# A change to a kernel

A Trainium2 kernel in raw Bass. Each change is traced through the code before it is run; then its result is given, and at the end why.

## The inputs

From the reference program:

~~~python
kernel_name = 'mk_flamingo_gated_d1_seqx_r8_3b777a'
~~~

The reference program's inputs, by name, type and shape:

~~~text
x: float32 [4, 256, 128]
ctx_2048: float32 [4, 256, 256]
mask_BxS2_fk1: float32 [4, 256]
g_xattn: float32 [1]
g_ffn: float32 [1]
L0_xattn_W_src: float32 [256, 256]
L0_xattn_b_src: float32 [256]
L0_xattn_W_tgt: float32 [128, 128]
L0_xattn_b_tgt: float32 [128]
L0_xattn_W_out: float32 [128, 256]
L0_xattn_b_out: float32 [128]
L0_ffn_router_w: float32 [128, 8]
L0_ffn_router_b: float32 [8]
L0_ffn_w1: float32 [8, 128, 1024]
L0_ffn_b1: float32 [8, 1024]
L0_ffn_w2: float32 [8, 512, 128]
L0_ffn_b2: float32 [8, 128]
~~~

## The kernel

This version passes the check below.

~~~python
import concourse.bass as bass
from concourse import mybir
from contextlib import ExitStack
B, S, D, F = 4, 256, 128, 256
H, HD = 8, 16
HP = 32
G, HG = 2, 4
P = 128
N = B * S
NT = N // P
E, HID = 8, 512
ROUTED = NT + E - 1
HC = HID // P
PAY = D + 1
EPS = 1e-5
MASKED = -2.0 ** 100
NOWHERE = 4 * N
A_WK, A_BQK, A_MASK, A_GATES, A_END = 0, 512, 516, 524, 526
B_ID, B_WQ, B_RW, B_RB, B_TRI, B_THR, B_PRI, B_ROW, B_TILE, B_TROW = 0, 128, 384, 392, 400, 528, 592, 600, 616, 736
B_END = 751
C_WV, C_WOX, C_WOA, C_BV, C_BO, C_END = 0, 256, 384, 512, 640, 768
assert B_TROW + ROUTED == B_END
def build(nc, x, ctxT, mask3, pack_a, pack_b, pack_c, w1, b1, w2, b2, out):
    f32, f32r, bf16, i32 = mybir.dt.float32, mybir.dt.float32r, mybir.dt.bfloat16, mybir.dt.int32
    ALU, ACT, AX = mybir.AluOpType, mybir.ActivationFunctionType, mybir.AxisListType
    ds = bass.ds
    slots = nc.dram_tensor("slots", (E * N + P, PAY), f32).ap()
    x1_dram = nc.dram_tensor("x1_dram", (N, D), f32).ap()
    with ExitStack() as ctx:
        def sb(name, shape, dt=f32):
            return ctx.enter_context(nc.sbuf_tensor(name, shape, dt))
        def sem(name):
            return ctx.enter_context(nc.semaphore(name))
        b_sb = sb("b_sb", [P, B_END])
        ident = b_sb[:, B_ID:B_ID + P]
        wq_sb = b_sb[:, B_WQ:B_WQ + G * P]
        rw_sb, rb_sb = b_sb[:, B_RW:B_RW + E], b_sb[:, B_RB:B_RB + E]
        c_sb = sb("c_sb", [P, C_END])
        wv_sb = c_sb[:, C_WV:C_WV + 2 * D].rearrange("p (f d) -> p f d", f=2)
        wox_sb, woa_sb = c_sb[:, C_WOX:C_WOX + D], c_sb[:, C_WOA:C_WOA + D]
        bv_sb, bo_sb = c_sb[:, C_BV:C_BV + D], c_sb[:, C_BO:C_BO + D]
        m_sb = sb("m_sb", [3, N + 2 * P + 2])
        mask3_sb, clear3_sb = m_sb[:, 0:N], m_sb[:, N + 2 * P:N + 2 * P + 2]
        sel3_sb = m_sb[:, N:N + 2 * P].rearrange("a (s p) -> a s p", s=2)
        maskcol_sb = sb("maskcol_sb", [P, NT])
        tg = sb("tg", [P, 2])
        warm = sb("warm", [1, 2])
        w1_sb = sb("w1_sb", [P, E * 2 * HID])
        w2_sb = sb("w2_sb", [P, E * HC * D])
        b2_sb = sb("b2_sb", [P, E * D])
        tri_bf = sb("tri_bf", [P, P], bf16)
        ones_bf = sb("ones_bf", [P, P], bf16)
        ones_f = sb("ones_f", [P, E])
        half_neg = sb("half_neg", [P, NT])
        stats = sb("stats", [P, NT, 6])
        mv = sb("mv", [P, NT, 2])
        veps = sb("veps", [P, NT])
        rstd = sb("rstd", [P, NT])
        stats2 = sb("stats2", [P, NT, 6])
        mv2 = sb("mv2", [P, NT, 2])
        veps2 = sb("veps2", [P, NT])
        rstd2 = sb("rstd2", [P, NT])
        xnT = sb("xnT", [P, N])
        k1 = sb("k1", [P, G, N])
        q1 = sb("q1", [P, G, N])
        k1r = sb("k1r", [P, G, N], f32r)
        q1r = sb("q1r", [P, G, N], f32r)
        vpad = sb("vpad", [P, NT, H, HP])
        negmax = sb("negmax", [P, 2, G, 2, P])
        q2 = sb("q2", [P, 2, G, S])
        x1 = sb("x1", [P, NT, D])
        qbd = sb("qbd", [P, 2, G, HG, S])
        probs = sb("probs", [P, G, 2, HG, S])
        o_sb = sb("o_sb", [P, G * S])
        rec = sb("rec", [P, 4, HG])
        attn = sb("attn", [P, 2, G, HG * HD])
        attnT = sb("attnT", [P, S])
        bot = sb("bot", [P, D])
        pay = sb("pay", [P, NT, PAY])
        xn2T = sb("xn2T", [P, S])
        xb = sb("xb", [P, NT, D])
        early = sb("early", [P, E * 2 * HID])
        b1_sb = early
        taken = [0]
        def carve(*shape):
            n = 1
            for d in shape:
                n *= d
            v = early[:, taken[0]:taken[0] + n]
            taken[0] += n
            return v.rearrange("p (a b) -> p a b", a=shape[0]) if len(shape) == 2 else v
        ctx_sb, maskkq, xn, x_sb = carve(2, N), carve(2, N), carve(NT, D), carve(NT, D)
        bmv, a_sb = carve(NT, D), carve(A_END)
        wk_sb = a_sb[:, A_WK:A_WK + 2 * G * P].rearrange("p (f o) -> p f o", f=2)
        bqk_sb = a_sb[:, A_BQK:A_BQK + 2 * G].rearrange("p (s g) -> p s g", s=2)
        assert taken[0] <= E * 2 * HID
        mask3b = probs[0:3, 0, 0, :, :].rearrange("p a b -> p (a b)")
        mask3t = q2[0:3, :, :, :].rearrange("p a b c -> p (a b c)")
        gsb, asb = k1[:, 0, :].rearrange("p (a b) -> p a b", a=2), k1[:, 1, :].rearrange("p (a b) -> p a b", a=2)
        sg, u = q1[:, 0, :].rearrange("p (a b) -> p a b", a=2), q1[:, 1, :].rearrange("p (a b) -> p a b", a=2)
        gT = xb[:, :, :].rearrange("p t d -> p (t d)").rearrange("p (a b) -> p a b", a=2)
        lg = sb("lg", [P, 2, E])
        lmax = sb("lmax", [P, 2])
        hit = sb("hit", [P, 2, E])
        key = sb("key", [P, 2, E])
        kmax = sb("kmax", [P, 2])
        onehot = sb("onehot", [P, NT, E], bf16)
        before = sb("before", [P, NT + 1, E], bf16)
        over = sb("over", [P, E, E])
        ntile = sb("ntile", [P, E])
        ends = sb("ends", [P, E])
        place = sb("place", [P, 2, E])
        placed = sb("placed", [P, 2, E])
        posf = sb("posf", [P, 2])
        pos = sb("pos", [P, NT], i32)
        past = sb("past", [P, ROUTED, E])
        npast = sb("npast", [P, ROUTED])
        expert = sb("expert", [P, ROUTED], i32)
        skip = sb("skip", [P, E])
        skipped = sb("skipped", [P, ROUTED, E])
        rowsum = sb("rowsum", [P, ROUTED])
        rowplus = sb("rowplus", [P, ROUTED])
        first_row = sb("first_row", [P, ROUTED], i32)
        fill = sb("fill", [P, PAY])
        xs = sb("xs", [P, 2, PAY])
        ids = sb("ids", [P, ROUTED], i32)
        x1g = sb("x1g", [P, 2, D])
        xT = sb("xT", [P, 2, P])
        yb = sb("yb", [P, 2, D])
        res = sb("res", [P, 2, D])
        bank = [ctx.enter_context(nc.psum_tensor(f"bank{i}", [P, 512], f32)) for i in range(8)]
        x_in, ctx_in, mask_in, a_in, b_in, c_in = map(sem, "x_in ctx_in mask_in a_in b_in c_in".split())
        w1_in, w2_in, b1_in = map(sem, "w1_in w2_in b1_in".split())
        pool_set, chain, pchain, achain = map(sem, "pool_set dve_step pool_step act_step".split())
        mask3_rdy, mask_ps, mask_rdy, var_rdy, rstd_rdy, xn_rdy = map(
            sem, "mask3_rdy mask_ps mask_rdy var_rdy rstd_rdy xn_rdy".split())
        xnT_ps, xnT_rdy, kq_ps, kq_rdy, kqr_rdy, v_ps, v_rdy, bmv_rdy, tg_rdy, xb_rdy = map(
            sem, "xnT_ps xnT_rdy kq_ps kq_rdy kqr_rdy v_ps v_rdy bmv_rdy tg_rdy xb_rdy".split())
        s1_ps, max_rdy, mt_ps, q2_rdy, qbd_rdy, s2_ps, exp_rdy, av_ps, o_rdy = map(
            sem, "s1_ps max_rdy mt_ps q2_rdy qbd_rdy s2_ps exp_rdy av_ps o_rdy".split())
        sum_ps, attn_rdy, proj_ps, var2_rdy, rstd2_rdy, xn2_rdy, xn2T_ps, xn2T_rdy, lg_ps, lg_rdy, hot_rdy = map(
            sem, "sum_ps attn_rdy proj_ps var2_rdy rstd2_rdy xn2_rdy xn2T_ps xn2T_rdy lg_ps lg_rdy hot_rdy".split())
        rank_ps, pos_rdy, expert_rdy, row_rdy, filled, id_rdy, sent, b2t_rdy, x1_rdy, x1_out, maskcol_rdy, col_rdy = map(
            sem, "rank_ps pos_rdy expert_rdy row_rdy filled id_rdy sent b2t_rdy x1_rdy x1_out maskcol_rdy col_rdy".split())
        oT_ps, norm_rdy, aT_ps = map(sem, "oT_ps norm_rdy aT_ps".split())
        ids_rdy, yb_rdy = sem("ids_rdy"), sem("yb_rdy")
        x1g_in = [sem("x1g_in0"), sem("x1g_in1")]
        xs_in = [sem("xs_in0"), sem("xs_in1")]
        out_done = [sem("out_done0"), sem("out_done1")]
        xT_ps, xT_rdy, hg_ps, ha_ps, g_rdy, a_rdy, sg_rdy, u_rdy, gT_ps, gT_rdy, y_ps, fin_rdy = map(
            sem, "xT_ps xT_rdy hg_ps ha_ps g_rdy a_rdy sg_rdy u_rdy gT_ps gT_rdy y_ps fin_rdy".split())
        block = ctx.enter_context(nc.Block())
        first_steps, loop_steps, last_steps = range(-2, 3), 5, range(13, ROUTED + 1)
        def steps(eng, step):
            for s in first_steps:
                step(s, s % 2, s // 2)
            with eng.Fori(0, loop_steps) as it:
                step(it * 2 + 3, 1, it + 1)
                step(it * 2 + 4, 0, it + 2)
            for s in last_steps:
                step(s, s % 2, s // 2)
        def is_tile(i):
            return not isinstance(i, int) or 0 <= i < ROUTED
        def is_first(i):
            return isinstance(i, int) and i == 0
        def later(i, lag):
            return not isinstance(i, int) or i >= lag
        @block.sync
        def _(sp):
            sp.dma_start(x_sb, x.rearrange("(t p) d -> p t d", p=P)).then_inc(x_in, 16)
            for half in range(2):
                cols = slice(half * 512, half * 512 + 512)
                sp.dma_start(ctx_sb[:, :, cols], ctxT.rearrange("(f p) t -> p f t", p=P)[:, :, cols]).then_inc(ctx_in, 16)
            sp.dma_start(c_sb[:, :], pack_c).then_inc(c_in, 16)
            sp.dma_start(w1_sb[:, :].rearrange("p (e f) -> p e f", e=E), w1.rearrange("e p f -> p e f")).then_inc(w1_in, 16)
            sp.dma_start(w2_sb[:, :].rearrange("p (e c d) -> p e c d", e=E, c=HC),
                         w2.rearrange("e (c p) d -> p e c d", p=P)).then_inc(w2_in, 16)
            sp.wait_ge(v_rdy, NT)
            sp.wait_ge(kq_rdy, 8)
            sp.wait_ge(xb_rdy, 1)
            sp.dma_start(b1_sb[:, :], b1.rearrange("e f -> (e f)").partition_broadcast(P)).then_inc(b1_in, 16)
            sp.dma_start(b2_sb[:, :], b2.rearrange("e f -> (e f)").partition_broadcast(P)).then_inc(b1_in, 16)
            for b in range(B):
                sp.wait_ge(x1_rdy, b + 1)
                sp.dma_start(x1_dram[b * S:(b + 1) * S, :].rearrange("(t p) d -> p t d", p=P),
                             x1[:, 2 * b:2 * b + 2, :]).then_inc(x1_out, 16)
            sp.wait_ge(row_rdy, 1)
            sp.wait_ge(sent, 16 * NT)
            def load(i, par):
                r = sp.value_load(first_row[0:1, ds(i, 1)], min_val=0, max_val=E * N)
                if later(i, 2):
                    sp.wait_ge(xT_ps, i - 1)
                    sp.wait_ge(ids_rdy, i - 1)
                sp.dma_start(xs[:, par, :], slots[ds(r, P), :]).then_inc(xs_in[par], 16)
            load(0, 0)
            load(1, 1)
            def step(s, par, half):
                if is_tile(s + 2) and later(s, 0):
                    load(s + 2, par)
            steps(sp, step)
            for par in range(2):
                sp.wait_ge(out_done[par], 16 * ((ROUTED + 1 - par) // 2))
        @block.gpsimd
        def _(pool):
            nc.gpsimd.memset(ones_bf[:, :], 1.0).then_inc(pool_set, 1)
            nc.gpsimd.memset(half_neg[:, :], -0.5).then_inc(pool_set, 1)
            nc.gpsimd.memset(fill[:, 0:D], 0.0).then_inc(pool_set, 1)
            nc.gpsimd.iota(fill[:, D:PAY].bitcast(i32), pattern=[[0, 1]], base=NOWHERE,
                           channel_multiplier=0).then_inc(pool_set, 1)
            nc.gpsimd.iota(pay[:, :, D:PAY].bitcast(i32), pattern=[[P, NT], [0, 1]], base=0,
                           channel_multiplier=1).then_inc(id_rdy, 1)
            def inverse_roots(n0, n1, var, tmp, root, ready, value, done):
                pool.wait_ge(ready, value)
                nc.gpsimd.tensor_scalar(tmp[:, n0:n1], var[:, n0:n1, 1], EPS, None, ALU.add).then_inc(pchain, 1)
                pchained[0] += 1
                pool.wait_ge(pchain, pchained[0])
                nc.gpsimd.tensor_tensor(root[:, n0:n1], tmp[:, n0:n1], half_neg[:, n0:n1], ALU.pow).then_inc(done, 1)
            pchained = [0]
            pool.wait_ge(pool_set, 4)
            inverse_roots(0, NT, mv, veps, rstd, var_rdy, 1, rstd_rdy)
            nc.gpsimd.memset(negmax[:, :, :, :, :], 0.0).then_inc(pool_set, 1)
            nc.gpsimd.memset(vpad[:, :, :, HD:HD + 1], 1.0).then_inc(pool_set, 1)
            nc.gpsimd.memset(vpad[:, :, :, HD + 1:HP], 0.0).then_inc(pool_set, 1)
            nc.gpsimd.memset(qbd[:, :, :, :, :], 0.0).then_inc(pool_set, 1)
            nc.gpsimd.memset(before[:, 0, :], 0.0).then_inc(pool_set, 1)
            nc.gpsimd.memset(ones_f[:, :], 1.0).then_inc(pool_set, 1)
            pool.wait_ge(a_in, 16)
            nc.gpsimd.tensor_copy(maskcol_sb[:, :], a_sb[:, A_MASK:A_MASK + NT]).then_inc(maskcol_rdy, 1)
            pool.wait_ge(c_in, 16)
            pool.wait_ge(maskcol_rdy, 1)
            nc.gpsimd.tensor_tensor(bmv, bv_sb.unsqueeze(1).broadcast_to([P, NT, D]),
                                    maskcol_sb[:, :].unsqueeze(2).broadcast_to([P, NT, D]), ALU.mult).then_inc(bmv_rdy, 1)
            pool.wait_ge(tg_rdy, 1)
            nc.gpsimd.tensor_scalar(bot[:, :], bo_sb, tg[:, 0:1], None, ALU.mult).then_inc(pchain, 1)
            pchained[0] += 1
            pool.wait_ge(pchain, pchained[0])
            pool.wait_ge(x_in, 16)
            nc.gpsimd.tensor_tensor(xb[:, :, :], x_sb, bot[:, :].unsqueeze(1).broadcast_to([P, NT, D]), ALU.add).then_inc(xb_rdy, 1)
            pool.dma_start(slots.rearrange("(i p) d -> p i d", p=P),
                           fill[:, :].unsqueeze(1).broadcast_to([P, E * N // P + 1, PAY])).then_inc(filled, 16)
            pool.wait_ge(b_in, 16)
            nc.gpsimd.tensor_copy(tri_bf[:, :], b_sb[:, B_TRI:B_TRI + P]).then_inc(pool_set, 1)
            for b in range(B):
                inverse_roots(2 * b, 2 * b + 2, mv2, veps2, rstd2, var2_rdy, b + 1, rstd2_rdy)
                if b == 0:
                    pool.wait_ge(b1_in, 32)
                    nc.gpsimd.tensor_scalar(b2_sb[:, :], b2_sb[:, :], tg[:, 1:2], None, ALU.mult).then_inc(b2t_rdy, 1)
                    pool.wait_ge(filled, 16)
                    pool.wait_ge(id_rdy, 1)
                pool.wait_ge(pos_rdy, b + 1)
                for t in range(2 * b, 2 * b + 2):
                    pool.indirect_dma_start(out=slots, out_offset=bass.IndirectOffsetOnAxis(ap=pos[:, t:t + 1], axis=0),
                                            in_=pay[:, t, :], in_offset=None).then_inc(sent, 16)
            nc.gpsimd.memset(x1g[:, :, :], 0.0).then_inc(pchain, 1)
            pool.wait_ge(pchain, pchained[0] + 1)
            pool.wait_ge(x1_out, 16 * B)
            def step(s, par, half):
                i = s + 1
                if is_tile(i):
                    pool.wait_ge(xs_in[1 - par], 16 * (i // 2 + 1))
                    nc.gpsimd.tensor_copy(ids[:, i:i + 1], xs[:, 1 - par, D:PAY].bitcast(i32)).then_inc(ids_rdy, 1)
                    pool.wait_ge(ids_rdy, i + 1)
                    if later(i, 2):
                        pool.wait_ge(fin_rdy, i - 1)
                    pool.indirect_dma_start(out=x1g[:, 1 - par, :], out_offset=None, in_=x1_dram,
                                            in_offset=bass.IndirectOffsetOnAxis(ap=ids[:, i:i + 1], axis=0),
                                            bounds_check=N - 1, oob_is_err=False).then_inc(x1g_in[1 - par], 16)
                i = s - 1
                if is_tile(i):
                    pool.wait_ge(fin_rdy, i + 1)
                    pool.indirect_dma_start(out=out, out_offset=bass.IndirectOffsetOnAxis(ap=ids[:, i:i + 1], axis=0),
                                            in_=res[:, 1 - par, :], in_offset=None, bounds_check=N - 1,
                                            oob_is_err=False).then_inc(out_done[1 - par], 16)
            for s in range(-2, ROUTED + 1):
                step(s, s % 2, s // 2)
        @block.scalar
        def _(act):
            act.dma_start(m_sb[:, :], mask3).then_inc(mask_in, 16)
            act.dma_start(a_sb, pack_a).then_inc(a_in, 16)
            act.dma_start(b_sb[:, :], pack_b).then_inc(b_in, 16)
            act.wait_ge(pool_set, 1)
            nc.scalar.activation(warm[:, 0:1], ones_bf[0:1, 0:1], ACT.Exp).then_inc(achain, 1)
            for side in range(2):
                act.wait_ge(mask_ps, side + 1)
                for half in range(2):
                    nc.scalar.activation(maskkq[:, side, half * 512:half * 512 + 512], bank[4 + 2 * side + half][:, :],
                                         ACT.Copy).then_inc(mask_rdy, 1)
            for half in range(2):
                act.wait_ge(xnT_ps, half + 1)
                nc.scalar.activation(xnT[:, half * 512:half * 512 + 512], bank[half][:, :], ACT.Copy).then_inc(xnT_rdy, 1)
            act.wait_ge(a_in, 16)
            nc.scalar.activation(tg[:, :], a_sb[:, A_GATES:A_GATES + 2], ACT.Tanh).then_inc(tg_rdy, 1)
            for n, (side, g, half) in enumerate(BLOCKS):
                src, dst = ((k1, k1r), (q1, q1r))[side]
                act.wait_ge(kq_rdy, n + 1)
                nc.scalar.activation(dst[:, g, half * 512:half * 512 + 512], src[:, g, half * 512:half * 512 + 512],
                                     ACT.Copy).then_inc(kqr_rdy, 1)
            act.wait_ge(pool_set, 10)
            def spread_queries(b):
                act.wait_ge(q2_rdy, b + 1)
                if b >= 2:
                    act.wait_ge(s2_ps, 8 * (b - 1))
                for j in range(HG):
                    nc.scalar.activation(qbd[HP * j:HP * (j + 1), b % 2, :, j, :], q2[HP * j:HP * (j + 1), b % 2, :, :],
                                         ACT.Copy).then_inc(qbd_rdy, 1)
            def exponentials(b, g):
                if b >= 1:
                    act.wait_ge(av_ps, 2 * (b - 1) + g + 1)
                for n in range(4):
                    st, hf = n // 2, n % 2
                    m = 8 * b + 4 * g + n
                    act.wait_ge(s2_ps, m + 1)
                    nc.scalar.activation(probs[:, g, st, 2 * hf:2 * hf + 2, :].rearrange("p j t -> p (j t)"),
                                         bank[4 + m % 2][:, :], ACT.Exp, scale=HD ** -0.5).then_inc(exp_rdy, 1)
            for b in range(B + 1):
                if b < B:
                    spread_queries(b)
                    exponentials(b, 0)
                if b >= 1:
                    act.wait_ge(aT_ps, b)
                    if b >= 2:
                        act.wait_ge(proj_ps, b - 1)
                    nc.scalar.activation(attnT[:, :], bank[7][:, 0:S], ACT.Copy).then_inc(attn_rdy, 1)
                if b < B:
                    exponentials(b, 1)
                    act.wait_ge(av_ps, 2 * b + 2)
                    if b >= 1:
                        act.wait_ge(oT_ps, b)
                    nc.scalar.activation(o_sb[:, :], bank[6][:, :], ACT.Copy).then_inc(o_rdy, 1)
                if b == B - 1:
                    nc.scalar.activation(warm[:, 1:2], ones_bf[0:1, 0:1], ACT.Sigmoid).then_inc(achain, 1)
                if b >= 1:
                    act.wait_ge(xn2T_ps, b)
                    nc.scalar.activation(xn2T[:, :], bank[7][:, 256:512], ACT.Copy).then_inc(xn2T_rdy, 1)
            def step(s, par, half):
                i = s + 1
                if is_tile(i):
                    act.wait_ge(g_rdy, i + 1)
                    if later(i, 2):
                        act.wait_ge(u_rdy, i - 1)
                    nc.scalar.activation(sg[:, 1 - par, :], gsb[:, 1 - par, :], ACT.Sigmoid).then_inc(sg_rdy, 1)
                i = s + 2
                if is_tile(i):
                    act.wait_ge(xT_ps, i + 1)
                    if later(i, 2):
                        act.wait_ge(ha_ps, i - 1)
                    nc.scalar.activation(xT[:, par, :], bank[4][:, 0:P], ACT.Copy).then_inc(xT_rdy, 1)
                i = s
                if is_tile(i):
                    act.wait_ge(gT_ps, i + 1)
                    if later(i, 2):
                        act.wait_ge(y_ps, i - 1)
                    nc.scalar.activation(gT[:, par, :], bank[5][:, :], ACT.Copy).then_inc(gT_rdy, 1)
            steps(act, step)
        @block.vector
        def _(dve):
            linked = [0]
            def link(ins):
                ins.then_inc(chain, 1)
                linked[0] += 1
                dve.wait_ge(chain, linked[0])
            dve.wait_ge(mask_in, 16)
            link(nc.vector.tensor_scalar(mask3t[:, :], mask3_sb[:, :], 0.0, clear3_sb[:, 0:1], ALU.is_equal, ALU.mult))
            nc.vector.scalar_tensor_tensor(mask3b[:, :], mask3_sb[:, :], clear3_sb[:, 1:2], mask3t[:, :],
                                           ALU.mult, ALU.add).then_inc(mask3_rdy, 1)
            dve.wait_ge(x_in, 16)
            for t in range(NT):
                last = nc.vector.bn_stats(stats[:, t, :], x_sb[:, t, :])
                if t < NT - 1:
                    last.then_inc(chain, 1)
                    linked[0] += 1
            link(last)
            for t in range(NT):
                last = nc.vector.bn_aggr(mv[:, t, :], stats[:, t, :])
            last.then_inc(var_rdy, 1)
            dve.wait_ge(var_rdy, 1)
            dve.wait_ge(rstd_rdy, 1)
            for t in range(NT):
                nc.vector.tensor_scalar(xn[:, t, :], x_sb[:, t, :], mv[:, t, 0:1], rstd[:, t:t + 1],
                                        ALU.subtract, ALU.mult).then_inc(xn_rdy, 1)
            def keys_queries(n):
                side, g, half = BLOCKS[n]
                cols = slice(half * 512, half * 512 + 512)
                dve.wait_ge(kq_ps, n + 1)
                nc.vector.scalar_tensor_tensor((k1, q1)[side][:, g, cols], bank[KQ_BANK[n]][:, :],
                                               bqk_sb[:, 1 - side, g:g + 1], maskkq[:, side, cols],
                                               ALU.add, ALU.mult).then_inc(kq_rdy, 1)
            def values():
                dve.wait_ge(bmv_rdy, 1)
                for t in range(NT):
                    dve.wait_ge(v_ps, t // 4 + 1)
                    nc.vector.scalar_tensor_tensor(vpad[:, t, :, 0:HD],
                                                   bank[V_BANK[t // 4]][:, t % 4 * D:t % 4 * D + D].rearrange("p (h d) -> p h d", h=H),
                                                   maskcol_sb[:, t:t + 1], bmv[:, t, :].rearrange("p (h d) -> p h d", h=H),
                                                   ALU.mult, ALU.add).then_inc(v_rdy, 1)
            def maxima(b, g):
                if b >= 2 and g == 0:
                    dve.wait_ge(mt_ps, b - 1)
                for j in range(HG):
                    dve.wait_ge(s1_ps, (2 * b + g) * HG + j + 1)
                    nc.vector.tensor_reduce(negmax[:, b % 2, g, :, HP * j + HD], bank[j][:, :].rearrange("p (t s) -> p t s", t=2),
                                            AX.X, ALU.max, negate=True).then_inc(max_rdy, 1)
            def normalise(b):
                dve.wait_ge(oT_ps, b + 1)
                o = bank[7][:, :].rearrange("p (n j c) -> p n j c", n=4, j=HG)
                link(nc.vector.reciprocal(rec[:, :, :], o[:, :, :, HD]))
                if b >= 1:
                    dve.wait_ge(aT_ps, b)
                for g in range(G):
                    nc.vector.tensor_tensor(attn[:, :, g, :].rearrange("p t (j d) -> p t j d", j=HG),
                                            o[:, 2 * g:2 * g + 2, :, 0:HD],
                                            rec[:, 2 * g:2 * g + 2, :].unsqueeze(3).broadcast_to([P, 2, HG, HD]),
                                            ALU.mult).then_inc(norm_rdy, 1)
            def residual(b):
                dve.wait_ge(proj_ps, b + 1)
                dve.wait_ge(xb_rdy, 1)
                nc.vector.scalar_tensor_tensor(x1[:, 2 * b:2 * b + 2, :],
                                               bank[7][:, 0:2 * D].rearrange("p (t d) -> p t d", t=2), tg[:, 0:1],
                                               xb[:, 2 * b:2 * b + 2, :], ALU.mult, ALU.add).then_inc(x1_rdy, 1)
                dve.wait_ge(x1_rdy, b + 1)
                nc.vector.bn_stats(stats2[:, 2 * b, :], x1[:, 2 * b, :]).then_inc(chain, 1)
                linked[0] += 1
                link(nc.vector.bn_stats(stats2[:, 2 * b + 1, :], x1[:, 2 * b + 1, :]))
                nc.vector.bn_aggr(mv2[:, 2 * b, :], stats2[:, 2 * b, :])
                nc.vector.bn_aggr(mv2[:, 2 * b + 1, :], stats2[:, 2 * b + 1, :]).then_inc(var2_rdy, 1)
            def second_norm(b):
                dve.wait_ge(var2_rdy, b + 1)
                dve.wait_ge(rstd2_rdy, b + 1)
                for t in range(2 * b, 2 * b + 2):
                    nc.vector.tensor_scalar(pay[:, t, 0:D], x1[:, t, :], mv2[:, t, 0:1], rstd2[:, t:t + 1],
                                            ALU.subtract, ALU.mult).then_inc(xn2_rdy, 1)
            def route(b):
                dve.wait_ge(lg_ps, b + 1)
                nc.vector.tensor_tensor(lg[:, :, :], bank[7][:, 0:2 * E].rearrange("p (t e) -> p t e", t=2),
                                        rb_sb[:, :].unsqueeze(1).broadcast_to([P, 2, E]), ALU.add).then_inc(lg_rdy, 1)
                dve.wait_ge(lg_rdy, b + 1)
                link(nc.vector.tensor_reduce(lmax[:, :], lg[:, :, :], AX.X, ALU.max))
                link(nc.vector.tensor_tensor(hit[:, :, :], lg[:, :, :], lmax[:, :].unsqueeze(2).broadcast_to([P, 2, E]), ALU.is_equal))
                link(nc.vector.tensor_tensor(key[:, :, :], hit[:, :, :],
                                             b_sb[:, B_PRI:B_PRI + E].unsqueeze(1).broadcast_to([P, 2, E]), ALU.mult))
                link(nc.vector.tensor_reduce(kmax[:, :], key[:, :, :], AX.X, ALU.max))
                nc.vector.tensor_tensor(onehot[:, 2 * b:2 * b + 2, :], key[:, :, :],
                                        kmax[:, :].unsqueeze(2).broadcast_to([P, 2, E]), ALU.is_equal).then_inc(hot_rdy, 1)
            def places(b):
                dve.wait_ge(hot_rdy, b + 1)
                for t in range(2 * b, 2 * b + 2):
                    nc.vector.tensor_tensor(before[:, t + 1, :], before[:, t, :], onehot[:, t, :], ALU.add).then_inc(col_rdy, 1)
                    dve.wait_ge(col_rdy, t + 1)
                dve.wait_ge(rank_ps, b + 1)
                link(nc.vector.tensor_tensor(place[:, :, :], bank[7][:, 32:32 + 2 * E].rearrange("p (t e) -> p t e", t=2),
                                             b_sb[:, B_ROW:B_ROW + 2 * E].rearrange("p (t e) -> p t e", t=2), ALU.add))
                link(nc.vector.tensor_tensor(placed[:, :, :], place[:, :, :], onehot[:, 2 * b:2 * b + 2, :], ALU.mult))
                link(nc.vector.tensor_reduce(posf[:, :], placed[:, :, :], AX.X, ALU.add))
                nc.vector.tensor_copy(pos[:, 2 * b:2 * b + 2], posf[:, :]).then_inc(pos_rdy, 1)
            dve.wait_ge(a_in, 16)
            dve.wait_ge(mask_rdy, 4)
            for n in range(6):
                keys_queries(n)
            dve.wait_ge(pool_set, 10)
            maxima(0, 0)
            keys_queries(6)
            keys_queries(7)
            maxima(0, 1)
            values()
            maxima(1, 0)
            maxima(1, 1)
            dve.wait_ge(b_in, 16)
            for b in range(B + 1):
                if b < B:
                    dve.wait_ge(mt_ps, b + 1)
                    if b >= 2:
                        dve.wait_ge(qbd_rdy, HG * (b - 1))
                    nc.vector.tensor_tensor(q2[:, b % 2, :, :], q1[:, :, b * S:(b + 1) * S],
                                            bank[7][:, :].rearrange("p (g t) -> p g t", g=G), ALU.add).then_inc(q2_rdy, 1)
                if b >= 1:
                    normalise(b - 1)
                    residual(b - 1)
                if b + 2 < B:
                    maxima(b + 2, 0)
                if b >= 1:
                    second_norm(b - 1)
                if b + 2 < B:
                    maxima(b + 2, 1)
                if b >= 1:
                    route(b - 1)
                    places(b - 1)
            total = bank[0][:, 0:E]
            link(nc.vector.tensor_tensor(over[:, :, :], total.unsqueeze(2).broadcast_to([P, E, E]),
                                         b_sb[:, B_THR:B_THR + E * E].rearrange("p (e k) -> p e k", e=E), ALU.is_gt))
            link(nc.vector.tensor_reduce(ntile[:, :], over[:, :, :], AX.X, ALU.add))
            nc.vector.tensor_scalar(skip[:, :], ntile[:, :], -float(P), float(N), ALU.mult, ALU.add).then_inc(chain, 1)
            linked[0] += 1
            link(nc.vector.tensor_tensor_scan(ends[:, :], ones_f[:, :], ntile[:, :], 0.0, ALU.mult, ALU.add))
            link(nc.vector.tensor_tensor(past[:, :, :], ends[:, :].unsqueeze(1).broadcast_to([P, ROUTED, E]),
                                         b_sb[:, B_TILE:B_TROW].rearrange("p (i e) -> p i e", i=ROUTED), ALU.is_le))
            link(nc.vector.tensor_tensor(skipped[:, :, :], past[:, :, :], skip[:, :].unsqueeze(1).broadcast_to([P, ROUTED, E]),
                                         ALU.mult))
            link(nc.vector.tensor_reduce(rowsum[:, :], skipped[:, :, :], AX.X, ALU.add))
            link(nc.vector.tensor_tensor(rowplus[:, :], rowsum[:, :], b_sb[:, B_TROW:B_END], ALU.add))
            nc.vector.tensor_scalar(first_row[:, :], rowplus[:, :], float(E * N), None, ALU.min).then_inc(row_rdy, 1)
            link(nc.vector.tensor_reduce(npast[:, :], past[:, :, :], AX.X, ALU.add))
            nc.vector.tensor_scalar(expert[:, :], npast[:, :], float(E - 1), None, ALU.min).then_inc(expert_rdy, 1)
            dve.wait_ge(expert_rdy, 1)
            dve.wait_ge(b2t_rdy, 1)
            def step(s, par, half):
                i = s + 1
                if is_tile(i):
                    if is_first(i):
                        dve.wait_ge(b1_in, 32)
                    e = dve.value_load(expert[0:1, ds(i, 1)], min_val=0, max_val=E - 1)
                    dve.wait_ge(hg_ps, i + 1)
                    nc.vector.tensor_tensor(gsb[:, 1 - par, :], bank[4 - 2 * par - 2][:, :],
                                            b1_sb[:, ds(e * (2 * HID) + HID, HID)], ALU.add).then_inc(g_rdy, 1)
                    dve.wait_ge(ha_ps, i + 1)
                    nc.vector.tensor_tensor(asb[:, 1 - par, :], bank[4 - 2 * par - 1][:, :],
                                            b1_sb[:, ds(e * (2 * HID), HID)], ALU.add).then_inc(a_rdy, 1)
                    dve.wait_ge(a_rdy, i + 1)
                    dve.wait_ge(sg_rdy, i + 1)
                    if later(i, 2):
                        dve.wait_ge(gT_ps, i - 1)
                    nc.vector.tensor_tensor(u[:, 1 - par, :], asb[:, 1 - par, :], sg[:, 1 - par, :], ALU.mult).then_inc(u_rdy, 1)
                i = s - 1
                if is_tile(i):
                    e = dve.value_load(expert[0:1, ds(i, 1)], min_val=0, max_val=E - 1)
                    dve.wait_ge(y_ps, i + 1)
                    nc.vector.scalar_tensor_tensor(yb[:, 1 - par, :], bank[6 + 1 - par][:, 0:D], tg[:, 1:2],
                                                   b2_sb[:, ds(e * D, D)], ALU.mult, ALU.add).then_inc(yb_rdy, 1)
                    pair = i // 2 if isinstance(i, int) else half - (1 - par)
                    dve.wait_ge(x1g_in[1 - par], 16 * (pair + 1))
                    if later(i, 2):
                        dve.wait_ge(out_done[1 - par], 16 * pair)
                    dve.wait_ge(yb_rdy, i + 1)
                    nc.vector.tensor_tensor(res[:, 1 - par, :], yb[:, 1 - par, :], x1g[:, 1 - par, :],
                                            ALU.add).then_inc(fin_rdy, 1)
            steps(dve, step)
        @block.tensor
        def _(pe):
            pe.wait_ge(pool_set, 1)
            for n in range(24):
                nc.tensor.matmul(bank[0][:, 0:P], ones_bf[:, :], ones_bf[:, :], start=True, stop=True)
            pe.wait_ge(mask3_rdy, 1)
            for side in range(2):
                for half in range(2):
                    mm = nc.tensor.matmul(bank[4 + 2 * side + half][:, :], sel3_sb[:, side, :],
                                          mask3b[:, half * 512:half * 512 + 512], start=True, stop=True)
                mm.then_inc(mask_ps, 1)
            def project(n):
                side, g, half = BLOCKS[n]
                cols = slice(half * 512, half * 512 + 512)
                if side == 0:
                    for f in range(2):
                        mm = nc.tensor.matmul(bank[KQ_BANK[n]][:, :], wk_sb[:, f, g * P:(g + 1) * P], ctx_sb[:, f, cols],
                                              start=f == 0, stop=f == 1)
                else:
                    mm = nc.tensor.matmul(bank[KQ_BANK[n]][:, :], wq_sb[:, g * P:(g + 1) * P], xnT[:, cols], start=True, stop=True)
                mm.then_inc(kq_ps, 1)
            pe.wait_ge(a_in, 16)
            pe.wait_ge(ctx_in, 32)
            project(0)
            project(1)
            pe.wait_ge(mask_rdy, 4)
            project(2)
            project(3)
            pe.wait_ge(b_in, 16)
            for t in range(NT):
                pe.wait_ge(xn_rdy, t + 1)
                mm = nc.tensor.transpose(bank[t // 4][:, t % 4 * P:t % 4 * P + P], xn[:, t, :], ident)
                if t % 4 == 3:
                    mm.then_inc(xnT_ps, 1)
            pe.wait_ge(xnT_rdy, 1)
            project(4)
            project(5)
            pe.wait_ge(xnT_rdy, 2)
            pe.wait_ge(kq_rdy, 4)
            project(6)
            project(7)
            def project_values():
                pe.wait_ge(c_in, 16)
                pe.wait_ge(kq_rdy, 6)
                for t in range(NT):
                    for f in range(2):
                        mm = nc.tensor.matmul(bank[V_BANK[t // 4]][:, t % 4 * D:t % 4 * D + D], ctx_sb[:, f, t * P:(t + 1) * P],
                                              wv_sb[:, f, :], start=f == 0, stop=f == 1)
                    if t % 4 == 3:
                        mm.then_inc(v_ps, 1)
            def scores_for_max(b, groups=range(G)):
                for g in groups:
                    n = 2 * b + g
                    for tt in range(2):
                        for j in range(HG):
                            if tt == 0 and n >= 1:
                                pe.wait_ge(max_rdy, (n - 1) * HG + j + 1)
                            q0 = b * S + tt * P
                            mm = nc.tensor.matmul(bank[j][:, tt * S:(tt + 1) * S], q1r[HP * j:HP * (j + 1), g, q0:q0 + P],
                                                  k1r[HP * j:HP * (j + 1), g, b * S:(b + 1) * S], start=True, stop=True)
                            if tt == 1:
                                mm.then_inc(s1_ps, 1)
            def transpose_max(b):
                pe.wait_ge(max_rdy, 2 * HG * (b + 1))
                if b >= 2:
                    pe.wait_ge(pos_rdy, b - 1)
                for g in range(G):
                    for tt in range(2):
                        c = (2 * g + tt) * P
                        mm = nc.tensor.transpose(bank[7][:, c:c + P], negmax[:, b % 2, g, tt, :], ident)
                mm.then_inc(mt_ps, 1)
            def scores(b, g):
                pe.wait_ge(qbd_rdy, HG * (b + 1))
                for n in range(4):
                    st, hf = n // 2, n % 2
                    m = 8 * b + 4 * g + n
                    if m >= 2:
                        pe.wait_ge(exp_rdy, m - 1)
                    k0 = b * S + st * P
                    nc.tensor.matmul(bank[4 + m % 2][:, :], k1[:, g, k0:k0 + P],
                                     qbd[:, b % 2, g, 2 * hf:2 * hf + 2, :].rearrange("p j t -> p (j t)"),
                                     start=True, stop=True).then_inc(s2_ps, 1)
            def values(b, g):
                if g == 0 and b >= 1:
                    pe.wait_ge(o_rdy, b)
                for st in range(2):
                    pe.wait_ge(exp_rdy, 8 * b + 4 * g + 2 * st + 2)
                    for j in range(HG):
                        mm = nc.tensor.matmul(bank[6][HP * j:HP * (j + 1), g * S:(g + 1) * S], vpad[:, 2 * b + st, HG * g + j, :],
                                              probs[:, g, st, j, :], start=st == 0, stop=st == 1)
                mm.then_inc(av_ps, 1)
            def transpose_output(b):
                pe.wait_ge(o_rdy, b + 1)
                for n in range(4):
                    mm = nc.tensor.transpose(bank[7][:, n * P:(n + 1) * P], o_sb[:, n * P:(n + 1) * P], ident)
                mm.then_inc(oT_ps, 1)
            def transpose_attention(b):
                pe.wait_ge(norm_rdy, 2 * (b + 1))
                for tt in range(2):
                    mm = nc.tensor.transpose(bank[7][:, tt * P:(tt + 1) * P], attn[:, tt, :, :].rearrange("p g c -> p (g c)"), ident)
                mm.then_inc(aT_ps, 1)
            def output_projection(b):
                pe.wait_ge(attn_rdy, b + 1)
                for tt in range(2):
                    t0 = b * S + tt * P
                    o = bank[7][:, tt * D:(tt + 1) * D]
                    nc.tensor.matmul(o, xnT[:, t0:t0 + P], wox_sb, start=True, stop=False)
                    mm = nc.tensor.matmul(o, attnT[:, tt * P:(tt + 1) * P], woa_sb, start=False, stop=True)
                mm.then_inc(proj_ps, 1)
            def transpose_norm(b):
                pe.wait_ge(xn2_rdy, 2 * (b + 1))
                for tt in range(2):
                    mm = nc.tensor.transpose(bank[7][:, 256 + tt * P:256 + tt * P + P], pay[:, 2 * b + tt, 0:D], ident)
                mm.then_inc(xn2T_ps, 1)
            def router(b):
                pe.wait_ge(xn2T_rdy, b + 1)
                for tt in range(2):
                    mm = nc.tensor.matmul(bank[7][:, tt * E:(tt + 1) * E], xn2T[:, tt * P:(tt + 1) * P], rw_sb,
                                          start=True, stop=True)
                mm.then_inc(lg_ps, 1)
            def ranks(b):
                pe.wait_ge(hot_rdy, b + 1)
                pe.wait_ge(pool_set, 11)
                r = bank[7][:, 32:32 + 2 * E].rearrange("p (t e) -> p t e", t=2)
                nc.tensor.matmul(r, tri_bf[:, :], onehot[:, 2 * b:2 * b + 2, :], start=True, stop=False)
                pe.wait_ge(col_rdy, 2 * b + 1)
                mm = nc.tensor.matmul(r, ones_bf[:, :], before[:, 2 * b:2 * b + 2, :], start=False, stop=True)
                if b == B - 1:
                    pe.wait_ge(col_rdy, NT)
                    mm = nc.tensor.matmul(bank[0][:, 0:E], ones_bf[:, :], before[:, NT, :], start=True, stop=True)
                mm.then_inc(rank_ps, 1)
            pe.wait_ge(kqr_rdy, 6)
            scores_for_max(0, [0])
            project_values()
            scores_for_max(0, [1])
            scores_for_max(1)
            pe.wait_ge(kqr_rdy, 8)
            pe.wait_ge(v_rdy, NT)
            for b in range(B + 1):
                if b < B:
                    transpose_max(b)
                    scores(b, 0)
                if b >= 1:
                    pe.wait_ge(q2_rdy, min(b + 1, B))
                    if b == B:
                        pe.wait_ge(pos_rdy, B - 1)
                    transpose_output(b - 1)
                if b < B:
                    values(b, 0)
                if b >= 1:
                    transpose_attention(b - 1)
                if b < B:
                    scores(b, 1)
                if b >= 1:
                    output_projection(b - 1)
                if b < B:
                    values(b, 1)
                if b + 2 < B:
                    scores_for_max(b + 2, [0])
                if b >= 1:
                    transpose_norm(b - 1)
                if b + 2 < B:
                    scores_for_max(b + 2, [1])
                if b >= 1:
                    router(b - 1)
                    ranks(b - 1)
            def step(s, par, half):
                i = s + 1
                if is_tile(i):
                    if is_first(i):
                        pe.wait_ge(w1_in, 16)
                        pe.wait_ge(expert_rdy, 1)
                    e = pe.value_load(expert[0:1, ds(i, 1)], min_val=0, max_val=E - 1)
                    pe.wait_ge(xT_rdy, i + 1)
                    if later(i, 2):
                        pe.wait_ge(a_rdy, i - 1)
                    nc.tensor.matmul(bank[2 * (1 - par)][:, :], xT[:, 1 - par, :], w1_sb[:, ds(e * (2 * HID) + HID, HID)],
                                     start=True, stop=True).then_inc(hg_ps, 1)
                    nc.tensor.matmul(bank[2 * (1 - par) + 1][:, :], xT[:, 1 - par, :], w1_sb[:, ds(e * (2 * HID), HID)],
                                     start=True, stop=True).then_inc(ha_ps, 1)
                i = s + 2
                if is_tile(i):
                    pe.wait_ge(xs_in[par], 16 * (half + 2))
                    if later(i, 1):
                        pe.wait_ge(xT_rdy, i)
                    nc.tensor.transpose(bank[4][:, 0:P], xs[:, par, 0:D], ident).then_inc(xT_ps, 1)
                i = s
                if is_tile(i):
                    pe.wait_ge(u_rdy, i + 1)
                    if later(i, 1):
                        pe.wait_ge(gT_rdy, i)
                    for c in range(HC):
                        mm = nc.tensor.transpose(bank[5][:, c * P:(c + 1) * P], u[:, par, c * P:(c + 1) * P], ident)
                    mm.then_inc(gT_ps, 1)
                i = s - 1
                if is_tile(i):
                    if is_first(i):
                        pe.wait_ge(w2_in, 16)
                    e = pe.value_load(expert[0:1, ds(i, 1)], min_val=0, max_val=E - 1)
                    pe.wait_ge(gT_rdy, i + 1)
                    if later(i, 2):
                        pe.wait_ge(fin_rdy, i - 1)
                    for c in range(HC):
                        mm = nc.tensor.matmul(bank[6 + 1 - par][:, 0:D], gT[:, 1 - par, c * P:(c + 1) * P],
                                              w2_sb[:, ds(e * (HC * D) + c * D, D)], start=c == 0, stop=c == HC - 1)
                    mm.then_inc(y_ps, 1)
            steps(pe, step)
BLOCKS = [(0, 0, 0), (0, 1, 0), (0, 0, 1), (0, 1, 1), (1, 0, 0), (1, 1, 0), (1, 0, 1), (1, 1, 1)]
KQ_BANK = [2, 3, 4, 5, 6, 7, 4, 5]
V_BANK = [6, 7]
def pad_heads(a):
    import numpy as np
    a = a.reshape(a.shape[:-1] + (H, HD))
    return np.concatenate([a, np.zeros(a.shape[:-1] + (HP - HD,), a.dtype)], -1).reshape(a.shape[:-2] + (H * HP,))
def shape_constants():
    import numpy as np
    f = np.float32
    c = np.zeros((P, B_END - B_TRI), f)
    o = -B_TRI
    c[:, o + B_TRI:o + B_TRI + P] = np.triu(np.ones((P, P), f), 1)
    c[:, o + B_THR:o + B_THR + E * E] = np.tile(np.arange(E) * P, E)
    c[:, o + B_PRI:o + B_PRI + E] = E - np.arange(E)
    c[:, o + B_ROW:o + B_ROW + 2 * E] = np.tile(np.arange(E) * N, 2)
    c[:, o + B_TILE:o + B_TROW] = np.repeat(np.arange(ROUTED), E)
    c[:, o + B_TROW:o + B_END] = np.arange(ROUTED) * P
    row = np.arange(P) % HP
    sel3 = np.zeros((3, 2, P), f)
    sel3[0, :, row < HD] = 1
    sel3[2, 0, row == HD] = 1
    sel3[1, 0, row == HD + 1] = 1
    sel3[2, 1, row == HD + 1] = 1
    clear3 = np.array([[0, 1], [MASKED, 0], [0, 1]], f)
    return c, np.concatenate([sel3.reshape(3, 2 * P), clear3], 1)
def kernel(x, ctx_2048, mask_BxS2_fk1, g_xattn, g_ffn, L0_xattn_W_src, L0_xattn_b_src, L0_xattn_W_tgt, L0_xattn_b_tgt,
           L0_xattn_W_out, L0_xattn_b_out, L0_ffn_router_w, L0_ffn_router_b, L0_ffn_w1, L0_ffn_b1, L0_ffn_w2, L0_ffn_b2):
    import numpy as np
    import concourse.bacc as bacc
    from concourse.bass_utils import run_bass_kernel_spmd as run
    a = np.asarray
    consts, sel3 = shape_constants()
    mask = a(mask_BxS2_fk1).reshape(1, N)
    w_src, b_src, w_out = a(L0_xattn_W_src), a(L0_xattn_b_src), a(L0_xattn_W_out)
    row = np.arange(P) % HP
    bq = pad_heads(a(L0_xattn_b_tgt)).reshape(G, P).T.copy()
    bk = pad_heads(b_src[:D]).reshape(G, P).T.copy()
    bq[row == HD + 1] = 1
    bk[(row == HD) | (row == HD + 1)] = 1
    def by_rows(m):
        return m.reshape(-1, P, m.shape[1]).transpose(1, 0, 2).reshape(P, -1)
    def on_all(v):
        return np.broadcast_to(v, (P, v.size))
    arrays = {
        "x": a(x).reshape(N, D),
        "ctxT": a(ctx_2048).reshape(N, F).T,
        "mask3": np.concatenate([np.concatenate([mask, mask, np.ones_like(mask)]), sel3], 1),
        "pack_a": np.concatenate([by_rows(pad_heads(w_src[:D].T)), bq, bk, mask.reshape(NT, P).T,
                                  on_all(a(g_xattn)), on_all(a(g_ffn))], 1),
        "pack_b": np.concatenate([np.eye(P, dtype=np.float32), pad_heads(a(L0_xattn_W_tgt).T), a(L0_ffn_router_w),
                                  on_all(a(L0_ffn_router_b)), consts], 1),
        "pack_c": np.concatenate([by_rows(w_src[D:].T), w_out[:, :D].T, w_out[:, D:].T, on_all(b_src[D:]),
                                  on_all(a(L0_xattn_b_out))], 1),
        "w1": a(L0_ffn_w1), "b1": a(L0_ffn_b1), "w2": a(L0_ffn_w2), "b2": a(L0_ffn_b2),
    }
    nc = bacc.Bacc("TRN2", target_bir_lowering=False, num_devices=1)
    arrays = {f"in_{k}": np.ascontiguousarray(v) for k, v in arrays.items()}
    args = [nc.dram_tensor(k, v.shape, mybir.dt.from_np(v.dtype), kind="ExternalInput").ap() for k, v in arrays.items()]
    out = nc.dram_tensor("out_0", (N, D), mybir.dt.float32, kind="ExternalOutput").ap()
    build(nc, *args, out)
    r = run(nc, [arrays], core_ids=[0])
    return np.asarray(r.results[0]["out_0"]).reshape(B, S, D)
~~~

## The check

Each version is built for the chip and then run in the instruction-level simulator with its race detector on. The run must end, and the outputs must be finite and agree with the reference within bounds. A version can fail by a data race, a semaphore race, a deadlock, NaN or inf, wrong values, a read of memory that it has not written, or a refusal by the build. The simulator fills memory that was never written with NaN and refuses most reads of bytes that still belong to an earlier tile.

## Change 1, to the kernel above

~~~diff
--- before.py
+++ after.py
@@ -98,6 +98,7 @@
         mask3t = q2[0:3, :, :, :].rearrange("p a b c -> p (a b c)")
         gsb, asb = k1[:, 0, :].rearrange("p (a b) -> p a b", a=2), k1[:, 1, :].rearrange("p (a b) -> p a b", a=2)
         sg, u = q1[:, 0, :].rearrange("p (a b) -> p a b", a=2), q1[:, 1, :].rearrange("p (a b) -> p a b", a=2)
+        x1g = probs[:, :, :, :, :].rearrange("p g s j t -> p (g s j t)")[:, 0:ROUTED * D]
         gT = xb[:, :, :].rearrange("p t d -> p (t d)").rearrange("p (a b) -> p a b", a=2)
         lg = sb("lg", [P, 2, E])
         lmax = sb("lmax", [P, 2])
@@ -124,7 +125,6 @@
         fill = sb("fill", [P, PAY])
         xs = sb("xs", [P, 2, PAY])
         ids = sb("ids", [P, ROUTED], i32)
-        x1g = sb("x1g", [P, 2, D])
         xT = sb("xT", [P, 2, P])
         yb = sb("yb", [P, 2, D])
         res = sb("res", [P, 2, D])
@@ -143,7 +143,7 @@
         rank_ps, pos_rdy, expert_rdy, row_rdy, filled, id_rdy, sent, b2t_rdy, x1_rdy, x1_out, maskcol_rdy, col_rdy = map(
             sem, "rank_ps pos_rdy expert_rdy row_rdy filled id_rdy sent b2t_rdy x1_rdy x1_out maskcol_rdy col_rdy".split())
         oT_ps, norm_rdy, aT_ps = map(sem, "oT_ps norm_rdy aT_ps".split())
-        ids_rdy, yb_rdy = sem("ids_rdy"), sem("yb_rdy")
+        ids_rdy, yb_rdy, x1g_clear = map(sem, "ids_rdy yb_rdy x1g_clear".split())
         x1g_in = [sem("x1g_in0"), sem("x1g_in1")]
         xs_in = [sem("xs_in0"), sem("xs_in1")]
         out_done = [sem("out_done0"), sem("out_done1")]
@@ -247,32 +247,30 @@
                     nc.gpsimd.tensor_scalar(b2_sb[:, :], b2_sb[:, :], tg[:, 1:2], None, ALU.mult).then_inc(b2t_rdy, 1)
                     pool.wait_ge(filled, 16)
                     pool.wait_ge(id_rdy, 1)
+                if b == B - 1:
+                    pool.wait_ge(av_ps, 2 * B)
+                    nc.gpsimd.memset(x1g[:, :], 0.0).then_inc(x1g_clear, 1)
                 pool.wait_ge(pos_rdy, b + 1)
                 for t in range(2 * b, 2 * b + 2):
                     pool.indirect_dma_start(out=slots, out_offset=bass.IndirectOffsetOnAxis(ap=pos[:, t:t + 1], axis=0),
                                             in_=pay[:, t, :], in_offset=None).then_inc(sent, 16)
-            nc.gpsimd.memset(x1g[:, :, :], 0.0).then_inc(pchain, 1)
-            pool.wait_ge(pchain, pchained[0] + 1)
             pool.wait_ge(x1_out, 16 * B)
-            def step(s, par, half):
-                i = s + 1
-                if is_tile(i):
-                    pool.wait_ge(xs_in[1 - par], 16 * (i // 2 + 1))
-                    nc.gpsimd.tensor_copy(ids[:, i:i + 1], xs[:, 1 - par, D:PAY].bitcast(i32)).then_inc(ids_rdy, 1)
+            pool.wait_ge(x1g_clear, 1)
+            def step(s):
+                i = s + 2
+                if is_tile(i):
                     pool.wait_ge(ids_rdy, i + 1)
-                    if later(i, 2):
-                        pool.wait_ge(fin_rdy, i - 1)
-                    pool.indirect_dma_start(out=x1g[:, 1 - par, :], out_offset=None, in_=x1_dram,
+                    pool.indirect_dma_start(out=x1g[:, i * D:(i + 1) * D], out_offset=None, in_=x1_dram,
                                             in_offset=bass.IndirectOffsetOnAxis(ap=ids[:, i:i + 1], axis=0),
-                                            bounds_check=N - 1, oob_is_err=False).then_inc(x1g_in[1 - par], 16)
+                                            bounds_check=N - 1, oob_is_err=False).then_inc(x1g_in[i % 2], 16)
                 i = s - 1
                 if is_tile(i):
                     pool.wait_ge(fin_rdy, i + 1)
                     pool.indirect_dma_start(out=out, out_offset=bass.IndirectOffsetOnAxis(ap=ids[:, i:i + 1], axis=0),
-                                            in_=res[:, 1 - par, :], in_offset=None, bounds_check=N - 1,
-                                            oob_is_err=False).then_inc(out_done[1 - par], 16)
+                                            in_=res[:, i % 2, :], in_offset=None, bounds_check=N - 1,
+                                            oob_is_err=False).then_inc(out_done[i % 2], 16)
             for s in range(-2, ROUTED + 1):
-                step(s, s % 2, s // 2)
+                step(s)
         @block.scalar
         def _(act):
             act.dma_start(m_sb[:, :], mask3).then_inc(mask_in, 16)
@@ -503,6 +501,10 @@
             dve.wait_ge(expert_rdy, 1)
             dve.wait_ge(b2t_rdy, 1)
             def step(s, par, half):
+                i = s + 2
+                if is_tile(i):
+                    dve.wait_ge(xs_in[par], 16 * (half + 2))
+                    nc.vector.tensor_copy(ids[:, ds(i, 1)], xs[:, par, D:PAY].bitcast(i32)).then_inc(ids_rdy, 1)
                 i = s + 1
                 if is_tile(i):
                     if is_first(i):
@@ -530,7 +532,7 @@
                     if later(i, 2):
                         dve.wait_ge(out_done[1 - par], 16 * pair)
                     dve.wait_ge(yb_rdy, i + 1)
-                    nc.vector.tensor_tensor(res[:, 1 - par, :], yb[:, 1 - par, :], x1g[:, 1 - par, :],
+                    nc.vector.tensor_tensor(res[:, 1 - par, :], yb[:, 1 - par, :], x1g[:, ds(i * D, D)],
                                             ALU.add).then_inc(fin_rdy, 1)
             steps(dve, step)
         @block.tensor
~~~

### Trace

1. Hunks in order.
- `x1g = probs[...]...[:, 0:ROUTED * D]`: x1g becomes a view of `probs`, 1920 of its 4096 columns, one 128-column slot per tile.
- The old `x1g` allocation [P, 2, D] goes.
- Semaphore `x1g_clear` is new.
- Pool: at b = 3 it waits `av_ps` 2*B and clears x1g. The later memset, with its `pchain` wait, goes. In its step the ids copy goes, the gather moves from s+1 to s+2, the waits on `xs_in` and on `fin_rdy, i - 1` before the gather go, and the scatter uses i % 2.
- DVE step: it gains the ids copy for tile s+2. The `res` add reads `x1g[:, ds(i * D, D)]`.

2. Sizes. `probs` holds G*2*HG*S = 2*2*4*256 = 4096 floats per partition. The view takes 15*128 = 1920, and the last slot is 1792..1919. Dimensions g, s, j, t are contiguous in the order of the rearrange, so the flattening is plain. SBUF use falls.

3. Does the clear meet a live read or write of `probs`? ACT writes it in `exponentials`, and PE reads it in `values`, which waits `exp_rdy` at 8b+4g+2st+2, up to 32. `values(3,1)` ends with `mm.then_inc(av_ps, 1)`, which makes `av_ps` 8. The Trainium skill's TensorE page says matmuls complete in program order, so 8 covers every PE read, and those reads cover every ACT write. The early `mask3b` bytes were read by PE matmuls before that. `pool.wait_ge(av_ps, 2 * B)` closes it.

4. Can that wait block? At b = 3 Pool has already passed `inverse_roots`, which waits for `var2_rdy` 4. That comes from `residual(3)` after PE's iteration 4, while `av_ps` 8 belongs to PE's iteration 3. The wait is already met. The removed `pchain` increment came after the last `inverse_roots`, so no later count uses it.

5. Clear against gather: out-of-bounds rows keep the zeros, so the memset must land before any gather. `pool.wait_ge(x1g_clear, 1)` stands ahead of the loop, which orders all eight cores' writes before the DMA is issued.

6. New DVE copy, values by hand. At s = -2, par 0, half -1, i = 0: wait `xs_in[0]` 16. At s = -1, par 1, half -1, i = 1: wait `xs_in[1]` 16. At s = 0, half 0, i = 2: wait `xs_in[0]` 32. In the loop s = 3 has par 1, half 1, i = 5: `xs_in[1]` 48, the third odd load. Last, s = 12, i = 14: half 6, `xs_in[0]` 128, the eighth even load. The tail s = 13 gives i = 15, which is not a tile. Both operands are int32 in SBUF, and the ids stay far below 2^24, so the copy is exact.

7. May SP overwrite xs before the copy? `load(i)` waits `ids_rdy, i - 1`, so tile i-2's copy is done, and `xT_ps, i - 1`, so its transpose is done. `ids_rdy` now has DVE as its only incrementer and counts in order. At most one load per parity is in flight.

8. Deadlock: DVE step s copies tile s+2, which needs SP's load of s+2, hence `xT_ps` s+1 and `ids_rdy` s+1. Tile s's transpose sits in PE step s-2, and needs `xT_rdy` s and the earlier `a_rdy`, both reached by DVE before step s. Pool step s needs ids s+2 (start of DVE step s), then `fin_rdy` s (end of DVE step s). The `res` add of tile s-1 needs `out_done` of tile s-3, scattered in Pool step s-2. No cycle appears.

9. Gather order now. Pool waits `ids_rdy, i + 1`, issues the gather, then does `.then_inc(x1g_in[i % 2], 16)`. The old `pool.wait_ge(fin_rdy, i - 1)` before it meant that tile i-2 had been added, hence gather i-2 had completed, before gather i was issued. The slots are now distinct, so the bytes no longer need that wait. Does the semaphore still need it?

10. First trips on Pool.
- s = -2: gather 0, +16 on `x1g_in[0]`.
- s = -1: gather 1, +16 on `x1g_in[1]`.
- s = 0: gather 2, +16 on `x1g_in[0]`; the scatter index -1 is no tile.
- s = 1: gather 3, then `fin_rdy` 1 and scatter 0.

Gather 2 needs only `ids_rdy` 3, from DVE's copy at the top of step 0. DVE's first wait on `x1g_in[0]` is for tile 0 at step 1: `dve.wait_ge(x1g_in[1 - par], 16 * (pair + 1))`, par 1, pair 0, value 16. Nothing between gather 0 and gather 2 waits for gather 0 to land.

11. So gathers 0 and 2 can both be in flight when DVE waits for 16. The Trainium skill's DMA page says the sixteen engines finish independently and that two in-flight DMAs sharing one semaphore can let the earlier threshold pass by the later one's increments; it asks for one semaphore per in-flight slot. Issue from the same Pool queue does not make the first 16 increments those of gather 0. The 16 can therefore be made up of increments from either gather.

12. Middle trip: Pool s = 6 issues gather 8 after scatter 4 of step 5, which followed `fin_rdy` 5. That does not prove gather 6 complete. DVE waits for tile 6 at step 7, par 1, pair 3, value 64, while gathers 6 and 8 may both increment `x1g_in[0]`. Last: gather 14 at s = 12 follows `fin_rdy` 11 (tile 10), so gather 12 may be open. The same gap repeats on every pair from the first.

13. Does another chain order gather i after gather i-2? DVE's ids copy for tile i is at step i-2, where its most recent add was tile i-4. SP and PE wait on no `x1g_in`. None does. The data consequence is a `res` add that may read x1g columns while gather 0 still writes them.

14. Remaining places. `res` and `out_done` keep their `out_done[1 - par]` wait of 16*pair, so only one scatter per parity is open. `x1g[:, ds(i * D, D)]` with i = s-1 runs 0..14, in range. The ids column read by the scatter was written before its gather.

15. Weighing: aliasing, clear, copy and indices all close. What stays open is `x1g_in`, whose threshold can be met by two unordered gathers once the `fin_rdy` wait is gone. It is met at the first wait for tile 0. An unordered read of the x1g columns follows from the same gap, but the ambiguous wait comes first. The forecast is a semaphore race on `x1g_in`.

Verdict before the run: it fails with a semaphore race (chance of passing: 13 in 100).

### Result

The version failed with a semaphore race.

~~~text
SemaphoreRace: DVE (I-1101) waits for semaphore $167 x1g_in0 >= 16, which can be met by Pool (I-292) (incremented it to 16) and also by Pool (I-300) (incremented it to 32): on hardware the wait may pass after either.
~~~

## Trying a fix

Steps 10 and 11 found it: the wait for x1g_in0 >= 16 is DVE's for tile 0; likely I-292 is gather 0, reaching 16, and I-300 gather 2, reaching 32. Each gather must follow its parity predecessor's landing; a Pool wait on that semaphore supplies this for both parities.

~~~diff
--- before.py
+++ after.py
@@ -261,4 +261,6 @@
                 if is_tile(i):
                     pool.wait_ge(ids_rdy, i + 1)
+                    if later(i, 2):
+                        pool.wait_ge(x1g_in[i % 2], 16 * (i // 2))
                     pool.indirect_dma_start(out=x1g[:, i * D:(i + 1) * D], out_offset=None, in_=x1_dram,
                                             in_offset=bass.IndirectOffsetOnAxis(ap=ids[:, i:i + 1], axis=0),
~~~

Gather 2 now waits for x1g_in0 at 16 and gather 3 for x1g_in1 at 16; gather 14 waits for 112, the total of seven even gathers. Every later increment follows those DVE counts. The new wait needs only a gather already issued, so it adds no cycle. The distinct slots, the clear and the ids copy stay. The remaining risk is a fault in the aliased view or the loop indices that the first stop hid. Chance of passing: 90 in 100.

The patched version passed the check.

The run confirms that the added wait orders the increments of `x1g_in`; the patched version was not run on a chip. The patch cures the fault and keeps the early gather and the distinct slots. It gives up overlap between two gathers of one parity, and the scatter of tile s-1 now also stands behind the landing of gather s. The dropped `pool.wait_ge(fin_rdy, i - 1)`, put back before the gather, is another place to mend.

## Why change 1 failed

The rule is on the Trainium skill's DMA page: early engine completions of a later DMA can fill an earlier threshold. By that page a chip would be harmed: the add for tile 0 could read x1g before gather 0 has landed (not run). Before the change, `pool.wait_ge(fin_rdy, i - 1)` protected these lines. An increment that a wait did not count is also safe when it is ordered after the counted ones, which the repair supplies.

The trace in hindsight. The forecast was right, and steps 9 to 11 decided it. Step 8 is false in "both reached by DVE before step s": `xT_rdy` is incremented by ACT's copy into `xT`, and only `a_rdy` by DVE; the absence of a cycle is unaffected. Step 4 is false in "after PE's iteration 4": `residual(3)` follows `output_projection(3)` inside that iteration, and the `transpose_norm(3)` that comes later in it waits, through `second_norm(3)`, for `var2_rdy` 4; the wait on `av_ps` is already met all the same. The recounted later trips of step 12 hold. The second fault named, the read of x1g columns still being written, is gone from the patched version, since the count for a tile now means that its own gather has landed. The patched version keeps the view of `probs`, its clear on `av_ps`, DVE's ids copy and the column indices, and its pass agrees with what steps 2 to 7 and 14 conclude of them.

To carry over. When a change gives in-flight DMAs separate buffers and drops the wait that kept them apart, check whether they still share a completion semaphore, and whether the earlier one is known complete before the later one is issued.
